# A change to a kernel

A Trainium2 kernel in Tile for eight cores. Each change is traced through the code before it is run; then its result is given, and at the end why.

## The inputs

From the reference program:

~~~python
kernel_name = 'mk_flamingo_gated_d1_seqx_r4_d4fdd2'
~~~

The reference program's inputs, by name, type and shape, before any split over the cores:

~~~text
x: bfloat16 [1, 2048, 256]
ctx_1024: bfloat16 [1, 1601, 256]
g_xattn: bfloat16 [1]
g_ffn: bfloat16 [1]
L0_ffn_gate_w: bfloat16 [256, 8]
L0_ffn_gate_b: bfloat16 [8]
L0_ffn_expert_w: bfloat16 [8, 256, 512]
L0_ffn_expert_b: bfloat16 [8, 512]
L0_ffn_out_w: bfloat16 [512, 256]
L0_ffn_out_b: bfloat16 [256]
~~~

## The kernel

This version passes the check below.

~~~python
import contextlib
from concourse import bass, mybir
from concourse.libnrt import PhysicalAddress
from concourse.replica_groups import get_dma_mask_from_physical, logical_to_physical_core_id
F32 = mybir.dt.float32
F16 = mybir.dt.float16
BF16 = mybir.dt.bfloat16
U32 = mybir.dt.uint32
ACTF = mybir.ActivationFunctionType
ALU = mybir.AluOpType
AX = mybir.AxisListType
ENG = mybir.EngineType
J = 13
LAST = 1601 - 12 * 128
CH = [(0, 5), (5, 9), (9, 13)]
PAIRS = [(0,), (1, 2), (3, 4), (5, 6), (7, 8), (9, 10), (11, 12)]
EPS = 1e-5
FIRST = [4, 1]
def input_shard_spec():
    ax = ("core_a", "core_b", "hbm")
    return {
        "x": (None, ax, None),
        "L0_ffn_expert_w": (ax, None, None),
    }
def kernel(tc, ins, outs):
    nc = tc.nc
    x, ctx = ins["x"], ins["ctx_1024"]
    out = outs[0]
    es = contextlib.ExitStack()
    with es:
        sb = es.enter_context(tc.sbuf_pool(name="sb", bufs=1))
        ps = es.enter_context(tc.psum_pool(name="ps", bufs=1))
        V, G, A_, P, SP = nc.vector, nc.gpsimd, nc.scalar, nc.tensor, nc.sync
        def S(shape, dt, name):
            return sb.tile(shape, dt, name=name)
        def PT(shape, dt):
            return ps.tile(shape, dt, name="pt", tag="t", bufs=2)
        def PS():
            return ps.tile([128, 2, 256], F32, name="pc", tag="s", bufs=3)
        def PW():
            return ps.tile([128, 2, 256], F32, name="pw", tag="w", bufs=1)
        xs = S([128, 2, 272], BF16, "xs")
        E = S([128, J, 272], BF16, "E")
        ew = S([128, 2, 512], BF16, "ew")
        ow = S([128, 4, 256], BF16, "ow")
        gw = S([128, 2, 8], BF16, "gw")
        gbb = S([128, 8], BF16, "gbb")
        eb = S([8, 512], BF16, "eb")
        ob = S([8, 256], BF16, "ob")
        gx = S([128, 1], BF16, "gx")
        gf = S([128, 1], BF16, "gf")
        ET = S([128, J, 2, 128], BF16, "ET")
        Wall = [S([128, 8, 256], BF16, "Wall%d" % c) for c in range(2)]
        Wme = [S([128, 256], BF16, "Wme%d" % c) for c in range(2)]
        stat = [S([128, 2, b - a], F32, "stat%d" % k) for k, (a, b) in enumerate(CH[:2])]
        stats = [S([128, 8, 2, b - a], F32, "stats%d" % k) for k, (a, b) in enumerate(CH[:2])]
        nl = CH[2][1] - CH[2][0]
        m2 = S([128, nl], F32, "m2")
        m2s = S([128, 8, nl], F32, "m2s")
        s2 = S([128, nl], F32, "s2")
        s2s = S([128, 8, nl], F32, "s2s")
        mine = [(stat[0][:, 0, :], stat[0][:, 1, :]), (stat[1][:, 0, :], stat[1][:, 1, :]), (m2[:], s2[:])]
        alls = [(stats[0][:, :, 0, :], stats[0][:, :, 1, :]), (stats[1][:, :, 0, :], stats[1][:, :, 1, :]), (m2s[:], s2s[:])]
        yme = S([128, 2, 256], BF16, "yme")
        yall = [S([128, 8, 256], BF16, "yall%d" % i) for i in range(2)]
        es.enter_context(tc.manual_schedule(engines={ENG.PE, ENG.Activation, ENG.DVE, ENG.Pool}))
        V.memset(E[64:128, 12, 0:256], 0.0)
        SP.dma_start(out=xs[:, :, 0:256], in_=x[0, :, :].rearrange("(p i) d -> p i d", i=2))
        for a, b in ((0, 4), (4, 8), (8, 12)):
            SP.dma_start(out=E[:, a:b, 0:256], in_=ctx[0, a * 128:b * 128, :].rearrange("(j p) d -> p j d", p=128))
        SP.dma_start(out=gf[:], in_=ins["g_ffn"][:].unsqueeze(0).to_broadcast([128, 1]))
        SP.dma_start(out=gx[:], in_=ins["g_xattn"][:].unsqueeze(0).to_broadcast([128, 1]))
        SP.dma_start(out=E[0:LAST, 12, 0:256], in_=ctx[0, 1536:1601, :])
        SP.dma_start(out=gw[:], in_=ins["L0_ffn_gate_w"][:, :].rearrange("(c p) e -> p c e", p=128))
        SP.dma_start(out=ew[:], in_=ins["L0_ffn_expert_w"][0, :, :].rearrange("(c p) h -> p c h", p=128))
        SP.dma_start(out=ow[:], in_=ins["L0_ffn_out_w"][:, :].rearrange("(c p) o -> p c o", p=128))
        SP.dma_start(out=eb[:], in_=ins["L0_ffn_expert_b"][:, :])
        SP.dma_start(out=ob[:], in_=ins["L0_ffn_out_b"][:].unsqueeze(0).to_broadcast([8, 256]))
        SP.dma_start(out=gbb[:], in_=ins["L0_ffn_gate_b"][:].unsqueeze(0).to_broadcast([128, 8]))
        with tc.collective(replica_groups=[list(range(8))],
                           shared_outs=[Wall[0][:], Wall[1][:], stats[0][:], stats[1][:], m2s[:], s2s[:], yall[0][:], yall[1][:]], sems=7) as cc:
            semW, semS0, semS1, semM2, semS2, semY0, semY1 = cc.sems
            px = [ps.tile([128, 512], F32, name="px0", tag="c0", bufs=1)]
            wz = S([128, 512], BF16, "wz")
            V.memset(wz[:], 0.0)
            def warm2(n):
                for _ in range(n):
                    P.matmul(scratch[:].rearrange("p a b -> p (a b)"), wz[:, 0:128], wz[:], start=True, stop=True)
            def warm(n, i=0):
                for _ in range(n):
                    P.matmul(px[i][:], wz[:, 0:128], wz[:], start=True, stop=True)
            mhalf = S([128, 2], F32, "mhalf")
            V.memset(mhalf[:], -0.5)
            tl = S([128, 1], F32, "tl")
            A_.activation(tl[:], mhalf[:, 0:1], ACTF.Exp)
            idb = S([128, 128], BF16, "idb")
            idh = S([128, 128], F16, "idh")
            G.memset(idb[:], 1.0)
            G.affine_select(out=idb[:], in_=idb[:], compare_op=ALU.is_equal, fill=0.0, base=0,
                            pattern=[[-1, 128]], channel_multiplier=1)
            M = S([128, 2, 256], BF16, "M")
            V.memset(M[:], -1.0 / 256.0)
            V.tensor_copy(idh[:], idb[:])
            for c in range(2):
                V.tensor_scalar(M[:, c, c * 128:(c + 1) * 128], idb[:], -1.0 / 256.0, None, ALU.add)
            warm(6)
            st1 = S([128, 2, 6], F32, "st1")
            mv1 = S([128, 2, 2], F32, "mv1")
            ve1 = S([128, 2], F32, "ve1")
            rs1 = S([128, 2], F32, "rs1")
            sd1 = S([128, 2], F32, "sd1")
            xn = S([128, 2, 256], F16, "xn")
            xnT = S([128, 2, 256], F16, "xnT")
            for i in range(2):
                V.bn_stats(st1[:, i, :], xs[:, i, 0:256])
            for i in range(2):
                V.bn_aggr(mv1[:, i, :], st1[:, i, :])
                V.tensor_scalar(ve1[:, i:i + 1], mv1[:, i, 1:2], EPS, None, ALU.add)
                G.tensor_tensor(rs1[:, i:i + 1], ve1[:, i:i + 1], mhalf[:, 0:1], ALU.pow)
            G.tensor_tensor(sd1[:], ve1[:], rs1[:], ALU.mult)
            iop = S([128, 1], F32, "iop")
            G.iota(iop[:], [[1, 1]], base=0, channel_multiplier=1, allow_small_or_imprecise_dtypes=True)
            iok = S([128, 1024], F16, "iok")
            G.iota(iok[:], [[1, 1024]], base=0, channel_multiplier=0, allow_small_or_imprecise_dtypes=True)
            Bp = S([128, 256], F16, "Bp")
            G.memset(Bp[:], 0.0)
            ioe = S([128, 128], F32, "ioe")
            G.iota(ioe[:], [[1, 128]], base=0, channel_multiplier=128, allow_small_or_imprecise_dtypes=True)
            def et(b, eng, tag="t"):
                js = PAIRS[b]
                pt = ps.tile([128, 2, 2, 128], BF16, name={"t": "pt", "s": "pc", "w": "pw"}[tag], tag=tag, bufs={"t": 2, "s": 3, "w": 1}[tag])
                for q, j in enumerate(js):
                    for c in range(2):
                        P.transpose(pt[:, q, c, :], E[:, j, c * 128:(c + 1) * 128], idb[:])
                n = len(js)
                (V.tensor_copy if eng == "v" else A_.copy)(ET[:, js[0]:js[0] + n, :, :], pt[:, 0:n])
            A = S([128, J, 256], F16, "A")
            maxes = {}
            def score(b, between=None):
                js = PAIRS[b]
                n = len(js)
                pc = PS()
                for q, j in enumerate(js):
                    for c in range(2):
                        P.matmul(pc[:, q, :], ET[:, j, c, :], xnT[:, c, :], start=(c == 0), stop=(c == 1))
                j = js[0]
                k = [k for k, (ja, jb) in enumerate(CH) if ja <= j < jb][0]
                o = j - CH[k][0]
                m, ss = mine[k]
                V.tensor_reduce(m[:, o:o + n], pc[:, 0:n, :], AX.X, ALU.max, negate=True)
                for q, j in enumerate(js):
                    A_.activation(A[:, j, :], pc[:, q, :], ACTF.Exp, bias=m[:, o + q:o + q + 1], accum_out=ss[:, o + q:o + q + 1])
                    if between is not None and q == 0:
                        between()
            def share(dst, src, sem, pat):
                inc = cc.remote_dma_broadcast_einops(dst, src, remote_sem=sem, repeat=pat)
                cc.wait_inc(sem, inc, acquire=[dst])
            tgx = S([128, 1], F32, "tgx")
            tgf = S([128, 1], F32, "tgf")
            ptx = [PT([128, 2, 128], F16), ps.tile([128, 2, 128], F16, name="px1", tag="c1", bufs=1)]
            def x_n(i):
                V.tensor_scalar(xn[:, i, :], xs[:, i, 0:256], mv1[:, i, 0:1], rs1[:, i:i + 1], ALU.subtract, ALU.mult)
            def x_T(i):
                for c in range(2):
                    P.transpose(ptx[i][:, c, :], xn[:, i, c * 128:(c + 1) * 128], idh[:])
                V.tensor_copy(xnT[:, :, i * 128:(i + 1) * 128], ptx[i][:])
            et(0, "a", "s")
            et(1, "a", "s")
            x_n(0)
            x_n(1)
            et(2, "a", "s")
            x_T(0)
            et(3, "a")
            x_T(1)
            px.append(ps.tile([128, 512], F32, name="px1", tag="c1", bufs=1))
            et(5, "v", "w")
            et(4, "a")
            score(0)
            A_.activation(tgf[:], gf[:], ACTF.Tanh)
            A_.activation(tgx[:], gx[:], ACTF.Tanh)
            score(1)
            et(6, "v")
            score(2)
            obg = S([8, 256], F32, "obg")
            G.tensor_scalar(obg[:], ob[:], tgf[0:8, :], None, ALU.mult)
            share(stats[0][:], stat[0][:], semS0, "R p k j -> S p R k j")
            score(3)
            ewT = S([128, 2, 4, 128], F16, "ewT")
            pt2 = [ps.tile([128, 4, 128], F32, name="pt", tag="t", bufs=2) for _ in range(2)]
            def ew_T(c):
                for h in range(4):
                    for k in range(2):
                        P.matmul(pt2[c][:, h, :], ew[:, k, h * 128:(h + 1) * 128], M[:, k, c * 128:(c + 1) * 128], start=(k == 0), stop=(k == 1))
            pgc = PW()
            for c in range(2):
                for k in range(2):
                    P.matmul(pgc[:, 0, c * 8:(c + 1) * 8], M[:, k, c * 128:(c + 1) * 128], gw[:, k, :], start=(k == 0), stop=(k == 1))
            for h in range(4):
                P.matmul(pgc[:, 0, 16 + h * 8:24 + h * 8], eb[:, h * 128:(h + 1) * 128], idb[0:8, 0:8], start=True, stop=True)
            gwc = S([128, 2, 8], F16, "gwc")
            V.tensor_copy(gwc[:].rearrange("p c e -> p (c e)"), pgc[:, 0, 0:16])
            ebT = S([128, 4, 8], BF16, "ebT")
            V.tensor_copy(ebT[:].rearrange("p h e -> p (h e)"), pgc[:, 0, 16:48])
            ew_T(0)
            score(4)
            share(stats[1][:], stat[1][:], semS1, "R p k j -> S p R k j")
            def wprime(c):
                pw = PS()
                for h in range(4):
                    P.matmul(pw[:, 0, :], ewT[:, c, h, :], ow[:, h, :], start=(h == 0), stop=(h == 3))
                return pw
            wincs = []
            def wsend(c, pw):
                A_.activation(Wme[c][:], pw[:, 0, :], ACTF.Copy, scale=tgf[:])
                wincs.append(cc.remote_dma_broadcast_einops(Wall[c][:], Wme[c][:], remote_sem=semW, repeat="R p o -> S p R o"))
                if c == 1:
                    cc.wait_inc(semW, sum(wincs), acquire=[Wall[0][:], Wall[1][:]])
            V.tensor_copy(ewT[:, 0], pt2[0][:])
            pg = PW()
            pgv = pg[:].rearrange("p a b -> p (a b)")[:, 0:15 * 8].rearrange("p (j e) -> p j e", e=8)
            A2 = S([128, J, 256], F16, "A2")
            wide = [jb - ja for ja, jb in CH]
            gm = [S([128, n], F32, "gm%d" % k) for k, n in enumerate(wide)]
            df = [S([128, 9, n], F32, "df%d" % k) for k, n in enumerate(wide)]
            ex = [S([128, 9, n], F32, "ex%d" % k) for k, n in enumerate(wide)]
            pr = [S([128, 8, n], F32, "pr%d" % k) for k, n in enumerate(wide)]
            Z = [S([128, n], F32, "Z%d" % k) for k, n in enumerate(wide)]
            rz = [S([128, n], F32, "rz%d" % k) for k, n in enumerate(wide)]
            sc = [S([128, n], F32, "sc%d" % k) for k, n in enumerate(wide)]
            def gmax(k):
                V.tensor_reduce(gm[k][:], alls[k][0].rearrange("p r j -> p j r"), AX.X, ALU.min)
            def diff(k):
                V.tensor_tensor(df[k][:, 0:8, :], gm[k][:].unsqueeze(1).to_broadcast([128, 8, wide[k]]), alls[k][0], ALU.subtract)
                V.tensor_tensor(df[k][:, 8, :], gm[k][:], mine[k][0], ALU.subtract)
            def expo(k):
                A_.activation(ex[k][:], df[k][:], ACTF.Exp)
            def prod(k):
                V.tensor_tensor(pr[k][:], ex[k][:, 0:8, :], alls[k][1], ALU.mult)
            def zsum(k):
                V.tensor_reduce(Z[k][:], pr[k][:].rearrange("p r j -> p j r"), AX.X, ALU.add)
            def recip(k):
                V.reciprocal(rz[k][:], Z[k][:])
            def scale(k):
                V.scalar_tensor_tensor(sc[k][:], rz[k][:], tgx[:], ex[k][:, 8, :], ALU.mult, ALU.mult)
            def a2(j, eng="v"):
                k = [k for k, (ja, jb) in enumerate(CH) if ja <= j < jb][0]
                f = sc[k][:, j - CH[k][0]:j - CH[k][0] + 1]
                if eng == "g":
                    G.tensor_scalar(A2[:, j, :], A[:, j, :], f, None, ALU.mult)
                elif eng == "a":
                    A_.activation(A2[:, j, :], A[:, j, :], ACTF.Copy, scale=f)
                else:
                    V.tensor_scalar(A2[:, j, :], A[:, j, :], f, None, ALU.mult)
            def att(j, i):
                P.matmul(px[i][:, 0:272], A2[:, j, i * 128:(i + 1) * 128], E[:, j, :], start=False, stop=(j == J - 1))
            def early():
                gmax(0)
                diff(0)
                expo(0)
            score(5, early)
            score(6)
            share(m2s[:], m2[:], semM2, "R p j -> S p R j")
            for j in range(J):
                for c in range(2):
                    P.matmul(pgv[:, j, :], ET[:, j, c, :], gwc[:, c, :], start=(c == 0), stop=(c == 1))
            for i in range(2):
                for c in range(2):
                    P.matmul(pgv[:, J + i, :], xnT[:, c, i * 128:(i + 1) * 128], gwc[:, c, :], start=(c == 0), stop=(c == 1))
            pw0 = wprime(0)
            ew_T(1)
            pb = PS()
            for h in range(4):
                P.matmul(pb[0:8, 0, :], ebT[:, h, :], ow[:, h, :], start=(h == 0), stop=(h == 3))
            xg = S([128, 2, 8], F32, "xg")
            prod(0)
            V.tensor_tensor(xg[:], pgv[:, J:J + 2, :], sd1[:].unsqueeze(2).to_broadcast([128, 2, 8]), ALU.mult)
            zsum(0)
            V.tensor_copy(E[:, :, 256:264], pgv[:, 0:J, :])
            G.tensor_copy(xs[:, :, 256:264], xg[:])
            G.tensor_tensor(xs[:, :, 264:272], xg[:], xs[:, :, 256:264], ALU.subtract)
            recip(0)
            V.tensor_tensor(E[:, :, 264:272], pgv[:, 0:J, :], E[:, :, 256:264], ALU.subtract)
            scale(0)
            for i in range(2):
                P.matmul(px[i][:, 0:272], idb[:], xs[:, i, :], start=True, stop=False)
            share(s2s[:], s2[:], semS2, "R p j -> S p R j")
            A_.copy(ewT[:, 1], pt2[1][:])
            gmax(1)
            a2(0)
            a2(3, "g")
            wsend(0, pw0)
            att(0, 0)
            att(0, 1)
            diff(1)
            expo(1)
            pw1 = wprime(1)
            a2(1)
            a2(2)
            a2(4, "a")
            wsend(1, pw1)
            for j in (1, 2):
                att(j, 0)
                att(j, 1)
            for j in (4, 3):
                att(j, 0)
                att(j, 1)
            prod(1)
            gmax(2)
            zsum(1)
            diff(2)
            expo(2)
            recip(1)
            scale(1)
            prod(2)
            a2(5)
            a2(7, "g")
            a2(8, "a")
            zsum(2)
            a2(6)
            recip(2)
            scale(2)
            for j in (5, 6, 8):
                att(j, 0)
                att(j, 1)
            att(7, 0)
            a2(9)
            a2(11, "a")
            a2(10)
            a2(12)
            V.scalar_tensor_tensor(Bp[0:8, :], pb[0:8, 0, :], tgf[0:8, :], obg[:], ALU.mult, ALU.add)
            nf = 9
            for j in (9, 10, 11, 12):
                att(j, 0)
            def T(shape, dt, name):
                return [S(shape, dt, name + str(i)) for i in range(2)]
            xh, xT = T([128, 256], F16, "xh"), T([128, 2, 128], F16, "xT")
            Ys = T([128, 8, 256], F16, "Ys")
            st, mv = S([128, 2, 6], F32, "st2"), S([128, 2, 2], F32, "mv2")
            ve, rs = S([128, 2], F32, "ve2"), S([128, 2], F32, "rs2")
            lsum, lg, mx = T([128, 8], F32, "lsum"), T([128, 8], F32, "lg"), T([128, 8], F32, "mx")
            ix, key, keyh = S([128, 2, 8], U32, "ix"), S([128, 2], F32, "key"), S([128, 2], F16, "keyh")
            dg, mkT = T([128, 8, 128], F16, "dg"), S([128, 2, 128], F16, "mkT")
            keyb = S([128, 128], F16, "keyb")
            mask = S([128, 8, 128], F16, "mask")
            xm = S([128, 2, 8, 128], F16, "xm")
            def to_h(i):
                if i == 0:
                    A_.copy(xh[i][:], px[i][:, 0:256])
                else:
                    A_.activation(xh[i][:], px[i][:, 0:256], ACTF.Copy, scale=rs[:, i:i + 1])
            def to_T(i):
                pt = PT([128, 2, 128], F16)
                for c in range(2):
                    P.transpose(pt[:, c, :], xh[i][:, c * 128:(c + 1) * 128], idh[:])
                A_.copy(xT[i][:], pt[:])
            def multiply(i, q, tag="s"):
                py = {"s": PS, "w": PW, "t": lambda: ps.tile([128, 2, 256], F32, name="pt", tag="t", bufs=2)}[tag]()
                for c in range(2):
                    P.matmul(py[:], xT[i][:, c, :], Wall[c][:, 2 * q:2 * q + 2, :], start=(c == 0), stop=(c == 1))
                return py
            def expert(i, q, tag="s"):
                py = multiply(i, q, tag)
                A_.copy(Ys[i][:, 2 * q:2 * q + 2, :], py[:])
            def pick(i, e, stop=False):
                P.matmul(px[i][:, 0:256], dg[i][:, e, :], Ys[i][:, e, :], start=False, stop=stop, skip_group_check=True)
            def bias(i, stop=False):
                P.matmul(px[i][:, 0:256], mkT[:, i, :], Bp[:], start=False, stop=stop, skip_group_check=True)
            def masks(a, b):
                V.tensor_tensor(mask[:, a:b, :], iok[:, a * 128:b * 128].rearrange("p (e t) -> p e t", t=128),
                                keyb[:].unsqueeze(1).to_broadcast([128, b - a, 128]), ALU.is_equal)
            def masked_x(a, b):
                V.tensor_tensor(xm[:, :, a:b, :], mask[:, a:b, :].unsqueeze(1).to_broadcast([128, 2, b - a, 128]),
                                xT[1][:].unsqueeze(2).to_broadcast([128, 2, b - a, 128]), ALU.mult)
            def masked_expert(e, stop=False):
                for c in range(2):
                    P.matmul(px[1][:, 0:256], xm[:, c, e, :], Wall[c][:, e, :], start=False, stop=(stop and c == 1), skip_group_check=True)
            def finish(i):
                A_.copy(yme[:, i, :], px[i][:, 0:256])
            to_h(0)
            V.bn_stats(st[:, 0, :], px[0][:, 0:256])
            for j in (7, 9, 10, 11, 12):
                att(j, 1)
            to_T(0)
            V.bn_stats(st[:, 1, :], px[1][:, 0:256])
            for i in range(2):
                V.bn_aggr(mv[:, i, :], st[:, i, :])
            V.tensor_scalar(ve[:], mv[:, :, 1], EPS, None, ALU.add)
            G.tensor_tensor(rs[:], ve[:], mhalf[:], ALU.pow)
            for i in range(2):
                V.tensor_reduce(lsum[i][:], px[i][:, 256:272].rearrange("p (h e) -> p e h", h=2), AX.X, ALU.add)
            expert(0, 0)
            to_h(1)
            expert(0, 1)
            for i in range(2):
                V.scalar_tensor_tensor(lg[i][:], lsum[i][:], rs[:, i:i + 1], gbb[:], ALU.mult, ALU.add)
            for i in range(2):
                V.max(mx[i][:], lg[i][:])
            for i in range(2):
                V.max_index(ix[:, i, :], mx[i][:], lg[i][:])
            V.tensor_scalar(key[:], ix[:, :, 0], 128.0, iop[:], ALU.mult, ALU.add)
            V.tensor_scalar(keyh[:], ix[:, :, 0], 128.0, iop[:], ALU.mult, ALU.add)
            V.tensor_scalar(dg[0][:].rearrange("p e t -> p (e t)"), iok[:], key[:, 0:1], rs[:, 0:1], ALU.is_equal, ALU.mult)
            py = multiply(0, 2)
            to_T(1)
            A_.copy(Ys[0][:, 4:6, :], py[:])
            expert(0, 3, "w")
            pk = ps.tile([128, 2, 128], F32, name="pt", tag="t", bufs=2)
            for i in (1, 0):
                P.matmul(pk[:, i, :], keyh[:, i:i + 1].to_broadcast([128, 128]), idh[:], start=True, stop=True)
            expert(1, 0, "t")
            V.tensor_copy(keyb[:], pk[:, 1, :])
            n = 2 * FIRST[1]
            V.tensor_tensor(mkT[:, 0, :], pk[:, 0, :], ioe[:], ALU.is_equal)
            masks(2, 4)
            V.tensor_scalar(dg[1][:, 0:n, :].rearrange("p e t -> p (e t)"), iok[:, 0:n * 128], key[:, 1:2], None, ALU.is_equal)
            masked_x(2, 4)
            masks(4, 8)
            V.tensor_tensor(mkT[:, 1, :], pk[:, 1, :], ioe[:], ALU.is_equal)
            masked_x(4, 6)
            masked_x(6, 8)
            for e in range(8):
                pick(0, e)
            bias(0, True)
            finish(0)
            for e in range(2, 4):
                masked_expert(e)
            pick(1, 0)
            pick(1, 1)
            bias(1)
            for e in range(4, 8):
                masked_expert(e, e == 7)
            finish(1)
            ov = out[0, :, :].rearrange("(r p i) d -> p r i d", p=128, i=2)
            for arm in tc.SwitchCoreId([ENG.Pool, ENG.SP], n=128):
                rank = arm.logical % 8
                base = arm.logical - rank
                root = logical_to_physical_core_id(base)
                pa0 = PhysicalAddress.from_phys(root)
                if rank != 0:
                    mask = get_dma_mask_from_physical(int(arm) % 128, root)
                    for i, sm in enumerate((semY0, semY1)):
                        cc.remote_dma(yall[i][:, rank], yme[:, i], remote_sem=sm, pid=pa0.pnc, routing_id=pa0.rid, dma_engine_mask=mask)
                else:
                    n = sum(bin(get_dma_mask_from_physical(logical_to_physical_core_id(base + r), root)).count("1")
                            for r in range(1, 8))
                    cc.wait_inc(semY0, n, acquire=[yall[0][:]])
                    cc.wait_inc(semY1, n, acquire=[yall[1][:]])
                    for i in range(2):
                        nc.sync.dma_start(out=ov[:, 0, i], in_=yme[:, i])
                        nc.sync.dma_start(out=ov[:, 1:8, i], in_=yall[i][:, 1:8])
~~~

## The check

Each version is built for the chip and then run in the instruction-level simulator with its race detector on. The run must end, and the outputs must be finite and agree with the reference within bounds. A version can fail by a data race, a semaphore race, a deadlock, NaN or inf, wrong values, a read of memory that it has not written, or a refusal by the build. The simulator fills memory that was never written with NaN and refuses most reads of bytes that still belong to an earlier tile. Tile gives a tile its slot at its first write; tiles of one tag take their slots in the order in which the code first writes them, while other ready work may be reordered; a deadlock over slots is found when the kernel is built.

## Change 1, to the kernel above

~~~diff
--- before.py
+++ after.py
@@ -191,21 +191,18 @@
                 for h in range(4):
                     for k in range(2):
                         P.matmul(pt2[c][:, h, :], ew[:, k, h * 128:(h + 1) * 128], M[:, k, c * 128:(c + 1) * 128], start=(k == 0), stop=(k == 1))
+            ew_T(0)
+            V.tensor_copy(ewT[:, 0], pt2[0][:])
+            score(4)
+            share(stats[1][:], stat[1][:], semS1, "R p k j -> S p R k j")
             pgc = PW()
             for c in range(2):
                 for k in range(2):
                     P.matmul(pgc[:, 0, c * 8:(c + 1) * 8], M[:, k, c * 128:(c + 1) * 128], gw[:, k, :], start=(k == 0), stop=(k == 1))
             for h in range(4):
                 P.matmul(pgc[:, 0, 16 + h * 8:24 + h * 8], eb[:, h * 128:(h + 1) * 128], idb[0:8, 0:8], start=True, stop=True)
-            gwc = S([128, 2, 8], F16, "gwc")
-            V.tensor_copy(gwc[:].rearrange("p c e -> p (c e)"), pgc[:, 0, 0:16])
-            ebT = S([128, 4, 8], BF16, "ebT")
-            V.tensor_copy(ebT[:].rearrange("p h e -> p (h e)"), pgc[:, 0, 16:48])
-            ew_T(0)
-            score(4)
-            share(stats[1][:], stat[1][:], semS1, "R p k j -> S p R k j")
             def wprime(c):
-                pw = PS()
+                pw = PS() if c else ps.tile([128, 2, 256], F32, name="pt", tag="t", bufs=2)
                 for h in range(4):
                     P.matmul(pw[:, 0, :], ewT[:, c, h, :], ow[:, h, :], start=(h == 0), stop=(h == 3))
                 return pw
@@ -215,9 +212,6 @@
                 wincs.append(cc.remote_dma_broadcast_einops(Wall[c][:], Wme[c][:], remote_sem=semW, repeat="R p o -> S p R o"))
                 if c == 1:
                     cc.wait_inc(semW, sum(wincs), acquire=[Wall[0][:], Wall[1][:]])
-            V.tensor_copy(ewT[:, 0], pt2[0][:])
-            pg = PW()
-            pgv = pg[:].rearrange("p a b -> p (a b)")[:, 0:15 * 8].rearrange("p (j e) -> p j e", e=8)
             A2 = S([128, J, 256], F16, "A2")
             wide = [jb - ja for ja, jb in CH]
             gm = [S([128, n], F32, "gm%d" % k) for k, n in enumerate(wide)]
@@ -253,84 +247,87 @@
                     V.tensor_scalar(A2[:, j, :], A[:, j, :], f, None, ALU.mult)
             def att(j, i):
                 P.matmul(px[i][:, 0:272], A2[:, j, i * 128:(i + 1) * 128], E[:, j, :], start=False, stop=(j == J - 1))
-            def early():
+            gwc = S([128, 2, 8], F16, "gwc")
+            ebT = S([128, 4, 8], BF16, "ebT")
+            xg = S([128, 2, 8], F32, "xg")
+            def early0():
+                V.tensor_copy(gwc[:].rearrange("p c e -> p (c e)"), pgc[:, 0, 0:16])
+                V.tensor_copy(ebT[:].rearrange("p h e -> p (h e)"), pgc[:, 0, 16:48])
+                pg = PW()
+                pgs['v'] = pgv = pg[:].rearrange("p a b -> p (a b)")[:, 0:15 * 8].rearrange("p (j e) -> p j e", e=8)
                 gmax(0)
                 diff(0)
                 expo(0)
-            score(5, early)
-            score(6)
-            share(m2s[:], m2[:], semM2, "R p j -> S p R j")
-            for j in range(J):
-                for c in range(2):
-                    P.matmul(pgv[:, j, :], ET[:, j, c, :], gwc[:, c, :], start=(c == 0), stop=(c == 1))
-            for i in range(2):
-                for c in range(2):
-                    P.matmul(pgv[:, J + i, :], xnT[:, c, i * 128:(i + 1) * 128], gwc[:, c, :], start=(c == 0), stop=(c == 1))
-            pw0 = wprime(0)
+            def early1():
+                pgv = pgs['v']
+                share(m2s[:], m2[:], semM2, "R p j -> S p R j")
+                for j in range(J):
+                    for c in range(2):
+                        P.matmul(pgv[:, j, :], ET[:, j, c, :], gwc[:, c, :], start=(c == 0), stop=(c == 1))
+                for i in range(2):
+                    for c in range(2):
+                        P.matmul(pgv[:, J + i, :], xnT[:, c, i * 128:(i + 1) * 128], gwc[:, c, :], start=(c == 0), stop=(c == 1))
+                pgs['w'] = wprime(0)
+                pgs['b'] = pb = PS()
+                for h in range(4):
+                    P.matmul(pb[0:8, 0, :], ebT[:, h, :], ow[:, h, :], start=(h == 0), stop=(h == 3))
+                prod(0)
+                V.tensor_tensor(xg[:], pgv[:, J:J + 2, :], sd1[:].unsqueeze(2).to_broadcast([128, 2, 8]), ALU.mult)
+                zsum(0)
+                gmax(1)
+                V.tensor_copy(E[:, :, 256:264], pgv[:, 0:J, :])
+                G.tensor_copy(xs[:, :, 256:264], xg[:])
+                G.tensor_tensor(xs[:, :, 264:272], xg[:], xs[:, :, 256:264], ALU.subtract)
+                recip(0)
+                diff(1)
+                expo(1)
+            pgs = {}
+            score(5, early0)
             ew_T(1)
-            pb = PS()
-            for h in range(4):
-                P.matmul(pb[0:8, 0, :], ebT[:, h, :], ow[:, h, :], start=(h == 0), stop=(h == 3))
-            xg = S([128, 2, 8], F32, "xg")
-            prod(0)
-            V.tensor_tensor(xg[:], pgv[:, J:J + 2, :], sd1[:].unsqueeze(2).to_broadcast([128, 2, 8]), ALU.mult)
-            zsum(0)
-            V.tensor_copy(E[:, :, 256:264], pgv[:, 0:J, :])
-            G.tensor_copy(xs[:, :, 256:264], xg[:])
-            G.tensor_tensor(xs[:, :, 264:272], xg[:], xs[:, :, 256:264], ALU.subtract)
-            recip(0)
+            score(6, early1)
+            pgv, pw0, pb = pgs['v'], pgs['w'], pgs['b']
+            scale(0)
             V.tensor_tensor(E[:, :, 264:272], pgv[:, 0:J, :], E[:, :, 256:264], ALU.subtract)
-            scale(0)
             for i in range(2):
                 P.matmul(px[i][:, 0:272], idb[:], xs[:, i, :], start=True, stop=False)
             share(s2s[:], s2[:], semS2, "R p j -> S p R j")
-            A_.copy(ewT[:, 1], pt2[1][:])
-            gmax(1)
             a2(0)
             a2(3, "g")
             wsend(0, pw0)
-            att(0, 0)
-            att(0, 1)
-            diff(1)
-            expo(1)
+            A_.copy(ewT[:, 1], pt2[1][:])
+            prod(1)
+            a2(1)
+            zsum(1)
+            gmax(2)
+            a2(2)
+            recip(1)
+            diff(2)
+            scale(1)
+            expo(2)
+            for j in (0, 1, 3):
+                att(j, 0)
+                att(j, 1)
             pw1 = wprime(1)
-            a2(1)
-            a2(2)
             a2(4, "a")
             wsend(1, pw1)
-            for j in (1, 2):
+            a2(5)
+            a2(7, "g")
+            prod(2)
+            a2(6)
+            zsum(2)
+            a2(8)
+            recip(2)
+            scale(2)
+            for j in (2, 4):
                 att(j, 0)
                 att(j, 1)
-            for j in (4, 3):
-                att(j, 0)
-                att(j, 1)
-            prod(1)
-            gmax(2)
-            zsum(1)
-            diff(2)
-            expo(2)
-            recip(1)
-            scale(1)
-            prod(2)
-            a2(5)
-            a2(7, "g")
-            a2(8, "a")
-            zsum(2)
-            a2(6)
-            recip(2)
-            scale(2)
-            for j in (5, 6, 8):
-                att(j, 0)
-                att(j, 1)
-            att(7, 0)
             a2(9)
             a2(11, "a")
             a2(10)
             a2(12)
             V.scalar_tensor_tensor(Bp[0:8, :], pb[0:8, 0, :], tgf[0:8, :], obg[:], ALU.mult, ALU.add)
-            nf = 9
-            for j in (9, 10, 11, 12):
-                att(j, 0)
+            for j, i in ((5, 0), (6, 0), (8, 0), (7, 0), (5, 1), (9, 0), (11, 0), (10, 0), (12, 0), (6, 1), (8, 1), (7, 1), (9, 1)):
+                att(j, i)
             def T(shape, dt, name):
                 return [S(shape, dt, name + str(i)) for i in range(2)]
             xh, xT = T([128, 256], F16, "xh"), T([128, 2, 128], F16, "xT")
@@ -344,10 +341,7 @@
             mask = S([128, 8, 128], F16, "mask")
             xm = S([128, 2, 8, 128], F16, "xm")
             def to_h(i):
-                if i == 0:
-                    A_.copy(xh[i][:], px[i][:, 0:256])
-                else:
-                    A_.activation(xh[i][:], px[i][:, 0:256], ACTF.Copy, scale=rs[:, i:i + 1])
+                A_.copy(xh[i][:], px[i][:, 0:256])
             def to_T(i):
                 pt = PT([128, 2, 128], F16)
                 for c in range(2):
@@ -361,10 +355,10 @@
             def expert(i, q, tag="s"):
                 py = multiply(i, q, tag)
                 A_.copy(Ys[i][:, 2 * q:2 * q + 2, :], py[:])
-            def pick(i, e, stop=False):
-                P.matmul(px[i][:, 0:256], dg[i][:, e, :], Ys[i][:, e, :], start=False, stop=stop, skip_group_check=True)
-            def bias(i, stop=False):
-                P.matmul(px[i][:, 0:256], mkT[:, i, :], Bp[:], start=False, stop=stop, skip_group_check=True)
+            def pick(i, e, dst, start=False):
+                P.matmul(dst, dg[i][:, e, :], Ys[i][:, e, :], start=start, stop=False, skip_group_check=True)
+            def bias(i):
+                P.matmul(px[i][:, 0:256], mkT[:, i, :], Bp[:], start=False, stop=True, skip_group_check=True)
             def masks(a, b):
                 V.tensor_tensor(mask[:, a:b, :], iok[:, a * 128:b * 128].rearrange("p (e t) -> p e t", t=128),
                                 keyb[:].unsqueeze(1).to_broadcast([128, b - a, 128]), ALU.is_equal)
@@ -373,63 +367,79 @@
                                 xT[1][:].unsqueeze(2).to_broadcast([128, 2, b - a, 128]), ALU.mult)
             def masked_expert(e, stop=False):
                 for c in range(2):
-                    P.matmul(px[1][:, 0:256], xm[:, c, e, :], Wall[c][:, e, :], start=False, stop=(stop and c == 1), skip_group_check=True)
-            def finish(i):
-                A_.copy(yme[:, i, :], px[i][:, 0:256])
+                    P.matmul(py1[:, 0, :], xm[:, c, e, :], Wall[c][:, e, :], start=False, stop=(stop and c == 1), skip_group_check=True)
+            def gate_logits(i):
+                V.scalar_tensor_tensor(lg[i][:], lsum[i][:], rs[:, i:i + 1], gbb[:], ALU.mult, ALU.add)
+            def gate_key(i, dst):
+                V.tensor_scalar(dst[:, i:i + 1], ix[:, i, 0:1], 128.0, iop[:], ALU.mult, ALU.add)
+            def stats2(i):
+                V.bn_stats(st[:, i, :], px[i][:, 0:256])
+            def aggr(i):
+                V.bn_aggr(mv[:, i, :], st[:, i, :])
+            def rstd(i):
+                V.tensor_scalar(ve[:, i:i + 1], mv[:, i, 1:2], EPS, None, ALU.add)
+                G.tensor_tensor(rs[:, i:i + 1], ve[:, i:i + 1], mhalf[:, 0:1], ALU.pow)
+            def logit_sum(i):
+                V.tensor_reduce(lsum[i][:], px[i][:, 256:272].rearrange("p (h e) -> p e h", h=2), AX.X, ALU.add)
             to_h(0)
-            V.bn_stats(st[:, 0, :], px[0][:, 0:256])
-            for j in (7, 9, 10, 11, 12):
+            stats2(0)
+            logit_sum(0)
+            aggr(0)
+            rstd(0)
+            to_T(0)
+            for j in (10, 11, 12):
                 att(j, 1)
-            to_T(0)
-            V.bn_stats(st[:, 1, :], px[1][:, 0:256])
-            for i in range(2):
-                V.bn_aggr(mv[:, i, :], st[:, i, :])
-            V.tensor_scalar(ve[:], mv[:, :, 1], EPS, None, ALU.add)
-            G.tensor_tensor(rs[:], ve[:], mhalf[:], ALU.pow)
-            for i in range(2):
-                V.tensor_reduce(lsum[i][:], px[i][:, 256:272].rearrange("p (h e) -> p e h", h=2), AX.X, ALU.add)
+            stats2(1)
+            logit_sum(1)
+            aggr(1)
+            rstd(1)
+            to_h(1)
             expert(0, 0)
-            to_h(1)
-            expert(0, 1)
-            for i in range(2):
-                V.scalar_tensor_tensor(lg[i][:], lsum[i][:], rs[:, i:i + 1], gbb[:], ALU.mult, ALU.add)
-            for i in range(2):
-                V.max(mx[i][:], lg[i][:])
-            for i in range(2):
-                V.max_index(ix[:, i, :], mx[i][:], lg[i][:])
-            V.tensor_scalar(key[:], ix[:, :, 0], 128.0, iop[:], ALU.mult, ALU.add)
-            V.tensor_scalar(keyh[:], ix[:, :, 0], 128.0, iop[:], ALU.mult, ALU.add)
+            py = multiply(0, 1)
+            to_T(1)
+            A_.copy(Ys[0][:, 2:4, :], py[:])
+            expert(0, 2)
+            expert(0, 3, "w")
+            expert(1, 0, "t")
+            gate_logits(0)
+            V.max(mx[0][:], lg[0][:])
+            V.max_index(ix[:, 0, :], mx[0][:], lg[0][:])
+            gate_key(0, key)
+            gate_logits(1)
+            gate_key(0, keyh)
+            V.max(mx[1][:], lg[1][:])
+            V.max_index(ix[:, 1, :], mx[1][:], lg[1][:])
+            gate_key(1, keyh)
+            gate_key(1, key)
             V.tensor_scalar(dg[0][:].rearrange("p e t -> p (e t)"), iok[:], key[:, 0:1], rs[:, 0:1], ALU.is_equal, ALU.mult)
-            py = multiply(0, 2)
-            to_T(1)
-            A_.copy(Ys[0][:, 4:6, :], py[:])
-            expert(0, 3, "w")
             pk = ps.tile([128, 2, 128], F32, name="pt", tag="t", bufs=2)
             for i in (1, 0):
                 P.matmul(pk[:, i, :], keyh[:, i:i + 1].to_broadcast([128, 128]), idh[:], start=True, stop=True)
-            expert(1, 0, "t")
             V.tensor_copy(keyb[:], pk[:, 1, :])
             n = 2 * FIRST[1]
-            V.tensor_tensor(mkT[:, 0, :], pk[:, 0, :], ioe[:], ALU.is_equal)
             masks(2, 4)
             V.tensor_scalar(dg[1][:, 0:n, :].rearrange("p e t -> p (e t)"), iok[:, 0:n * 128], key[:, 1:2], None, ALU.is_equal)
             masked_x(2, 4)
+            V.tensor_tensor(mkT[:, 0, :], pk[:, 0, :], ioe[:], ALU.is_equal)
             masks(4, 8)
             V.tensor_tensor(mkT[:, 1, :], pk[:, 1, :], ioe[:], ALU.is_equal)
             masked_x(4, 6)
             masked_x(6, 8)
             for e in range(8):
-                pick(0, e)
-            bias(0, True)
-            finish(0)
+                pick(0, e, px[0][:, 0:256])
+            py1 = PS()
+            for e in range(2):
+                pick(1, e, py1[:, 0, :], e == 0)
+            bias(0)
+            A_.copy(yme[:, 0, :], px[0][:, 0:256])
             for e in range(2, 4):
                 masked_expert(e)
-            pick(1, 0)
-            pick(1, 1)
             bias(1)
+            y1 = S([128, 256], F32, "y1")
+            A_.copy(y1[:], px[1][:, 0:256])
             for e in range(4, 8):
                 masked_expert(e, e == 7)
-            finish(1)
+            V.scalar_tensor_tensor(yme[:, 1, :], py1[:, 0, :], rs[:, 1:2], y1[:], ALU.mult, ALU.add)
             ov = out[0, :, :].rearrange("(r p i) d -> p r i d", p=128, i=2)
             for arm in tc.SwitchCoreId([ENG.Pool, ENG.SP], n=128):
                 rank = arm.logical % 8
~~~

### Trace

1. Hunks in order.
- `ew_T(0)` and its copy move ahead of `score(4)`. `pgc` (tag w) is written after `share(stats[1]...)`. `wprime(0)` takes tag t instead of s. The gwc/ebT copies leave this place.
- `pg = PW()` moves into `early0`. The pgv matmuls, m2 share, `wprime(0)`, pb, xg and the E/xs columns move into `early1`, between the two exps of `score(6)`. `ew_T(1)` moves before `score(6)`. The softmax merge and `att` order change, and `a2(8)` moves to Vector.
- `to_h(1)` loses its rs scale.
- `pick` and `bias` change arguments.
- Masked experts and the picks of i=1 accumulate in `py1` (tag s) instead of px[1].
- Gate arithmetic is split per i. New tile `y1`; Vector writes `yme[:, 1]`.

2. Banks. Tags t 2, s 3, w 1, c0 1, c1 1 make 8 banks, the whole of PSUM as the Trainium skill gives it. No tag grows. Each `[128,2,256]` or `[128,4,128]` F32 tile is 2048 bytes, one bank.

3. Tag t order: et(3), et(4), et(6), pt2[0], pt2[1], pw0, to_T(0), to_T(1), expert(1,0), pk. Could pw0 be stuck while pt2[1] is still unread? pt2[1] is read only by `A_.copy(ewT[:, 1], pt2[1][:])`, after `wsend(0, pw0)`, so pw0 must get the other slot. That was pt2[0]'s, and `V.tensor_copy(ewT[:, 0], pt2[0][:])` now stands before `score(4)`, so it is free. to_T(0) needs one of pt2[1] and pw0; both readers stand far earlier on Activation. expert(1,0) and pk follow the two to_T copies, whose readers depend on neither.

4. Tag s order: score(4), score(5), score(6), pb, pw1, expert(0,0), multiply(0,1), expert(0,2), py1. pb is first written inside `early1`, while score(6)'s bank still awaits the exp of j=12. Does it need that bank? No: three slots, and score(4)'s was released by its exps of j=7, 8. pw1 takes score(5)'s, released after the exp of j=10. expert(0,0) takes score(6)'s. multiply(0,1) needs pb's: the `Bp[0:8, :]` instruction reads pb on Vector before any expert, and depends on no expert. py1 needs expert(0,0)'s bank, read by an Activation copy long before.

5. Tag w: et(5), pgc, pg, expert(0,3). pg is first written in `early1`; pgc's readers, the gwc and ebT copies, are the first lines of `early0`. expert(0,3) waits on `E[:, :, 264:272]`, pg's last reader. Names: `pgs = {}` runs before `score(5, early0)`, 'v' is set there and read in `early1`; 'w' and 'b' are set in `early1` and read after `score(6)`. gwc, ebT, xg are created before either call.

6. Is m2 complete when `early1` shares it? CH[2] is (9, 13). Pair 5 writes m2[:, 0:2]. Pair 6 writes m2[:, 2:4] by `V.tensor_reduce`, which precedes the q loop and so `between()`. s2 is shared after `score(6)` returns, so column 3 is written. stats[1] covers j=5..8, pairs 3 and 4, both before its share.

7. A cycle across engines or cores? Activation: exp 9, expo(0), exp 10, exp 11, expo(1), exp 12. expo(1) needs diff(1) and gmax(1), hence every core's stats[1], which each core sends after its own score(4) without needing anything from expo(1). So s2 on one core waits for stats[1] of others, never the reverse. Vector in `early1`: prod(0) needs expo(0), ahead of exp 10; xg needs the pgv matmuls, which need gwc, ahead of gmax(0). gmax(2) needs m2s, shared at the top of `early1`. prod(2) needs s2s; if shares sit on Pool behind the xs copies, those need only xg. wprime(1) stands behind att 0, 1, 3, which need a2(1) and scale(0), not s2s. wsend(1) stands behind expo(2), which needs m2 from all, sent earlier. No ring.

8. Attention counts. i=0: 0,1,3,2,4,5,6,8,7,9,11,10,12, thirteen, with j=12 last carrying stop. i=1: 0,1,3,2,4, then 5,6,8,7,9, then 10,11,12, thirteen. Both open with the idb matmul, start=True. `scale(1)` precedes a2(5) to a2(8); `scale(2)` precedes a2(9). Columns 256:272 of E are written by Vector before the first att in the code.

9. Scaling of i=1. Formerly xh[1] carried rs. Now xh[1], xT[1], xm and Ys[1] are all unscaled, and dg[1] is a plain 0/1 mask. py1 sums picks 0, 1 and masked experts 2 to 7, all unscaled. The last line gives py1·rs[:,1:2] + y1, where y1 is px[1] after `bias(1)`: residual plus gated bias. The residual and bias escape the scale, as they must. Half 0 keeps rs in dg[0]. The logits use rs separately in `gate_logits`. Is anything scaled twice? No other consumer of xT[1] exists.

10. Accumulation bits. `pick(1, 0, py1[:, 0, :], True)` clears the py1 bank and overwrites; the next pick and all masked matmuls use start=False on the same 256 columns. `bias(1)` in between writes px[1], a different bank, so the skill's rule on two groups in one bank does not bite. In px[0] and px[1] the start=False additions land where att set the bits; nothing starts anew there.

11. Bank sharing. px[0] is read by `to_h(0)` and `stats2(0)` on two engines, px[1] likewise; Tile orders same-bank pairs across engines. The att(10..12, 1) writes go to c1 while px[0] is read in c0.

12. Operands. Final Vector instruction: one PSUM tensor input, py1, one SBUF input, y1, scalar rs [128,1]: the skill allows one PSUM input. y1 is 1024 bytes, no space concern. gate_key on `[128,1]` has the same kinds of operand as before; keys reach 1023, exact in F16. rs, ve, mv slices are each written for their own i before their reads. dg[1] and Ys[1] cover e=0,1 only, which is what picks read; masks 2:8 are written in two pieces before their masked_x.

13. Output. yme[:, 1] now comes from Vector rather than Activation; the remote sends and the `dma_start` read it through the same tile, so the dependence is recorded by access.

14. Weighing. No fault was found. The riskiest access is pw0 in tag t beside the unread pt2[1], closed by the early `V.tensor_copy(ewT[:, 0], pt2[0][:])`; next is the late rs scale, closed by the final `scalar_tensor_tensor`. How the collective helper queues its sends is not printed, but send order stays stats0, stats1, m2, s2, W0, W1. The forecast is a pass.

Verdict before the run: it passes the check (chance of passing: 87 in 100).

### Result

The version passed the check.

## Why change 1 passed

A near version read memory that it had not written, or went out of bounds:

~~~text
concourse.bass_interp.WorkerFailure: Worker process crashed during simulation: 1 (exit code 1), 2 (exit code 1), 3 (exit code 1), 4 (exit code 1), 5 (exit code 1), 6 (exit code 1), 7 (exit code 1), 8 (exit code 1)
Worker 1 raised RuntimeError: Attempt to read data for sbuf tensor df0_315 (id: 58) accessed memory that's uninitialized
(The other workers' errors are in this exception's `raised`, and on stderr.)
~~~

From that version to this one:

~~~diff
--- before.py
+++ after.py
@@ -248,40 +248,43 @@
             def att(j, i):
                 P.matmul(px[i][:, 0:272], A2[:, j, i * 128:(i + 1) * 128], E[:, j, :], start=False, stop=(j == J - 1))
+            gwc = S([128, 2, 8], F16, "gwc")
+            ebT = S([128, 4, 8], BF16, "ebT")
+            xg = S([128, 2, 8], F32, "xg")
             def early0():
+                V.tensor_copy(gwc[:].rearrange("p c e -> p (c e)"), pgc[:, 0, 0:16])
+                V.tensor_copy(ebT[:].rearrange("p h e -> p (h e)"), pgc[:, 0, 16:48])
+                pg = PW()
+                pgs['v'] = pgv = pg[:].rearrange("p a b -> p (a b)")[:, 0:15 * 8].rearrange("p (j e) -> p j e", e=8)
+                gmax(0)
+                diff(0)
                 expo(0)
             def early1():
+                pgv = pgs['v']
+                share(m2s[:], m2[:], semM2, "R p j -> S p R j")
+                for j in range(J):
+                    for c in range(2):
+                        P.matmul(pgv[:, j, :], ET[:, j, c, :], gwc[:, c, :], start=(c == 0), stop=(c == 1))
+                for i in range(2):
+                    for c in range(2):
+                        P.matmul(pgv[:, J + i, :], xnT[:, c, i * 128:(i + 1) * 128], gwc[:, c, :], start=(c == 0), stop=(c == 1))
+                pgs['w'] = wprime(0)
+                pgs['b'] = pb = PS()
+                for h in range(4):
+                    P.matmul(pb[0:8, 0, :], ebT[:, h, :], ow[:, h, :], start=(h == 0), stop=(h == 3))
+                prod(0)
+                V.tensor_tensor(xg[:], pgv[:, J:J + 2, :], sd1[:].unsqueeze(2).to_broadcast([128, 2, 8]), ALU.mult)
+                zsum(0)
+                gmax(1)
+                V.tensor_copy(E[:, :, 256:264], pgv[:, 0:J, :])
+                G.tensor_copy(xs[:, :, 256:264], xg[:])
+                G.tensor_tensor(xs[:, :, 264:272], xg[:], xs[:, :, 256:264], ALU.subtract)
+                recip(0)
+                diff(1)
                 expo(1)
+            pgs = {}
             score(5, early0)
             ew_T(1)
-            gwc = S([128, 2, 8], F16, "gwc")
-            V.tensor_copy(gwc[:].rearrange("p c e -> p (c e)"), pgc[:, 0, 0:16])
-            ebT = S([128, 4, 8], BF16, "ebT")
-            V.tensor_copy(ebT[:].rearrange("p h e -> p (h e)"), pgc[:, 0, 16:48])
-            pg = PW()
-            pgv = pg[:].rearrange("p a b -> p (a b)")[:, 0:15 * 8].rearrange("p (j e) -> p j e", e=8)
-            gmax(0)
-            diff(0)
             score(6, early1)
-            share(m2s[:], m2[:], semM2, "R p j -> S p R j")
-            for j in range(J):
-                for c in range(2):
-                    P.matmul(pgv[:, j, :], ET[:, j, c, :], gwc[:, c, :], start=(c == 0), stop=(c == 1))
-            for i in range(2):
-                for c in range(2):
-                    P.matmul(pgv[:, J + i, :], xnT[:, c, i * 128:(i + 1) * 128], gwc[:, c, :], start=(c == 0), stop=(c == 1))
-            pw0 = wprime(0)
-            pb = PS()
-            for h in range(4):
-                P.matmul(pb[0:8, 0, :], ebT[:, h, :], ow[:, h, :], start=(h == 0), stop=(h == 3))
-            prod(0)
-            xg = S([128, 2, 8], F32, "xg")
-            V.tensor_tensor(xg[:], pgv[:, J:J + 2, :], sd1[:].unsqueeze(2).to_broadcast([128, 2, 8]), ALU.mult)
-            zsum(0)
-            gmax(1)
-            V.tensor_copy(E[:, :, 256:264], pgv[:, 0:J, :])
-            G.tensor_copy(xs[:, :, 256:264], xg[:])
-            G.tensor_tensor(xs[:, :, 264:272], xg[:], xs[:, :, 256:264], ALU.subtract)
-            recip(0)
-            diff(1)
+            pgv, pw0, pb = pgs['v'], pgs['w'], pgs['b']
             scale(0)
             V.tensor_tensor(E[:, :, 264:272], pgv[:, 0:J, :], E[:, :, 256:264], ALU.subtract)
~~~

The easiest break lies in the callbacks: `score` calls `between()` inside its own loop, so the text position of `diff` and `expo` decides whether `df` has a writer yet. In the passing version `early0` holds `gmax(0)`, `diff(0)`, `expo(0)` in that order. `diff(0)` fills rows 0:8 and row 8 of `df[0]`, which is all that `A_.activation(ex[k][:], df[k][:], ACTF.Exp)` reads. `early1` likewise puts `gmax(1)` and `diff(1)` before `expo(1)`.

In the near version `early0` held only `expo(0)`, while `gmax(0)` and `diff(0)` stood after `score(5, early0)`. The message names `df0_315` as uninitialized, which is that read. `expo(1)` in the near `early1` also preceded `diff(1)`; that read would be `df1`'s, and the run stopped before showing it.

The deciding rule comes from the check and the message: an activation's read of an F32 SBUF tile before any write to it is refused. A write traced later gives the earlier read no producer to wait for.

The moved blocks keep their producers too: the `gwc` and `ebT` copies run in `early0`, before the matmuls in `early1` read them, and `pgs['v']`, `pgs['w']` and `pgs['b']` are set before `pgv, pw0, pb = pgs['v'], pgs['w'], pgs['b']`. What the near version would do on a chip is not run.

The trace in hindsight. The forecast was right. Steps 5 and 7 carry it: step 5 checks the callbacks' names and `gwc`/`ebT`, and step 7 notes that expo(1) "needs diff(1) and gmax(1)". No step names the writer of `df[0]` before `expo(0)`, the read on which the near version failed, and step 14 ranks `pw0` as riskiest instead.

Step 1 is false in "E/xs columns move into `early1`": `E[:, :, 264:272]` is still written after `score(6, early1)`. It is also false that `ew_T(0)` moves ahead of `score(4)`: it already stood there, and only its copy passes `score(4)`. Step 3 is false in "Tag t order: et(3), et(4)": `ptx[0]`, a tag t tile, is written first by `x_T(0)`; the slot argument for `pw0` is unaffected.

The pass shows that the collective helper's queueing, which step 14 could not see, made no fault in the simulated run; it does not show how the sends are queued.

To carry over. When work is moved into a callback that runs in the middle of another helper, check for each tile read there that its writer is traced before that read, here `diff(k)` before `expo(k)`.
